# A change to a kernel

A Trainium2 kernel in Tile for eight cores. Each change is traced through the code before it is run; then its result is given, and at the end why.

## The inputs

From the reference program:

~~~python
kernel_name = 'mk_adaln_d1_jaxref_r4_b24731'
~~~

The reference program's inputs, by name, type and shape, before any split over the cores:

~~~text
L0_attn_x: bfloat16 [1, 4096, 256]
L0_attn_Wq: bfloat16 [256, 256]
L0_attn_Wk: bfloat16 [256, 256]
L0_attn_Wv: bfloat16 [256, 256]
L0_attn_Wg: bfloat16 [256, 256]
L0_attn_Wgk1: bfloat16 [256, 16]
L0_attn_Wgk2: bfloat16 [16, 256]
L0_attn_bgk2: bfloat16 [256]
L0_attn_gamma: bfloat16 [256]
L0_attn_beta: bfloat16 [256]
L0_attn_Wout: bfloat16 [256, 256]
L0_ffn_W1: bfloat16 [8, 256, 1024]
L0_ffn_b1: bfloat16 [8, 1024]
L0_ffn_W2: bfloat16 [8, 1024, 256]
L0_ffn_b2: bfloat16 [8, 256]
L0_ffn_Wr: bfloat16 [256, 8]
L0_ffn_br: bfloat16 [8]
L0_c: bfloat16 [1, 256]
L0_wmod: bfloat16 [256, 1536]
~~~

## The kernel

This version passes the check below. Parts that the changes do not touch are left out, as marked.

~~~python
import numpy as np
import ml_dtypes
from contextlib import ExitStack
import concourse.bass as bass
import concourse.tile as tile
from concourse import mybir
F32 = mybir.dt.float32
BF = mybir.dt.bfloat16
ACT = mybir.ActivationFunctionType
ALU = mybir.AluOpType
NPBF = ml_dtypes.bfloat16
GROUPS = [list(range(8))]
NOSYNC = mybir.DependencyInfo(mybir.DependencyClass.NoSync, mybir.DependencyReason.DATA)
SYNC = mybir.DependencyInfo(mybir.DependencyClass.Sync, mybir.DependencyReason.DATA)
CAP = 192
# ... lines 16 to 18 left out
def _consts():
    i = np.arange(128)
    ident = np.eye(128)
    causal = (i[:, None] <= i[None, :]).astype(np.float32)
    tri_mid = (causal - 0.5) * (-1.0 / 16)
    strict = (i[:, None] < i[None, :]).astype(np.float32)
    same = (i[:, None] // 16 == i[None, :] // 16).astype(np.float32)
    blk = (i[:, None] // 16 == np.arange(8)[None, :]).astype(np.float32)
    par = ((i[:, None] // 16) % 2 == np.arange(2)[None, :]).astype(np.float32)
# ... lines 28 to 36 left out
    coef = np.broadcast_to((coef * (-1.0 / 16)).reshape(1, 48), (128, 48))
    iota = np.broadcast_to(np.arange(1, CAP + 1)[None, :], (128, CAP))
    up = (np.arange(4)[:, None] // 2 + np.arange(8)[None, :]) % 2 == 0
    sgn = np.broadcast_to(np.where(up, 1.0, -1.0).reshape(1, 32), (128, 32))
    off = np.broadcast_to(np.where(up, 1.0, float(CAP)).reshape(1, 32), (128, 32))
    a = np.concatenate([ident, tri_mid, same, blk, par, vmask, coef], axis=1)
    b = np.concatenate([causal, strict, np.ones((128, 128)), iota, sgn, off], axis=1)
# ... lines 44 to 48 left out
def kernel(tc: tile.TileContext, ins: dict, outs: list) -> None:
# ... lines 50 to 52 left out
    T = x_d.shape[1]
    NT = T // 128
    V, S, G, P, Y = nc.vector, nc.scalar, nc.gpsimd, nc.tensor, nc.sync
# ... lines 56 to 63 left out
    def preload(name):
        p = S.preload_act_table_set(name)
# ... lines 66 to 70 left out
    def act(*a, **k):
        i = S.activation(*a, **k)
        tc.add_manual_dep(i.ins, state["pre"].ins.name, NOSYNC, reason="table order")
        state["since"].append(i)
        return i
    with ExitStack() as es:
        sb = es.enter_context(tc.sbuf_pool(name="sb", bufs=1))
        wk = es.enter_context(tc.sbuf_pool(name="wk", bufs=2))
        ps = es.enter_context(tc.psum_pool(name="ps", bufs=1))
        def pt(shape, dt, name, tag, bufs):
            return ps.tile(shape, dt, name=name, tag=tag, bufs=bufs)
        tr = lambda shape, dt, name: pt(shape, dt, name, "tr", 2)
        mm = lambda shape, dt, name: pt(shape, dt, name, "mm", 2)
        sct = lambda shape, dt, name: pt(shape, dt, name, "sc", 2)
        acct = lambda shape, dt, name: pt(shape, dt, name, "acc", 2)
# ... lines 86 to 92 left out
        S.dma_start(out=c_sb[:], in_=ins["L0_c"][0].rearrange("(k p) -> p k", p=128))
        S.dma_start(out=csta[:], in_=csta_d[:, :])
# ... lines 95 to 99 left out
        S.dma_start(out=wgk1[:], in_=kview("L0_attn_Wgk1"))
        wgk2 = sb.tile([17, 256], BF, name="wgk2")
        G.dma_start(out=wgk2[0:16, :], in_=ins["L0_attn_Wgk2"][:, :])
        G.dma_start(out=wgk2[16:17, :], in_=ins["L0_attn_bgk2"][:].unsqueeze(0))
        wq = sb.tile([128, 2, 256], BF, name="wq")
        wkv = sb.tile([128, 2, 512], BF, name="wkv")
        wg = sb.tile([128, 2, 256], BF, name="wg")
        wo = sb.tile([128, 2, 256], BF, name="wo")
        Y.dma_start(out=wkv[:, :, 0:256], in_=kview("L0_attn_Wk"))
        Y.dma_start(out=wkv[:, :, 256:512], in_=kview("L0_attn_Wv"))
        Y.dma_start(out=wq[:], in_=kview("L0_attn_Wq"))
        rank_sb = sb.tile([128, 2], F32, name="rank_sb")
        Y.dma_start(out=rank_sb[:], in_=rank_d[bass.ds(pid_y, 1), :].broadcast_to([128, 2]))
# ... lines 113 to 116 left out
        Y.dma_start(out=wo[:], in_=kview("L0_attn_Wout"))
# ... lines 118 to 121 left out
        wr = sb.tile([128, 2, 8], BF, name="wr")
        Y.dma_start(out=wr[:], in_=kview("L0_ffn_Wr"))
# ... lines 124 to 127 left out
        w1 = [sb.tile([128, 2, 1024], BF, name=f"w1_{e}") for e in range(8)]
        w2 = [sb.tile([128, 8, 256], BF, name=f"w2_{e}") for e in range(8)]
        def load_expert(e):
            a = Y.dma_start(out=w1[e][:], in_=ins["L0_ffn_W1"][e].rearrange("(k p) n -> p k n", p=128))
            b = Y.dma_start(out=w2[e][:], in_=ins["L0_ffn_W2"][e].rearrange("(b p) n -> p b n", p=128))
# ... lines 133 to 141 left out
        ident = cut(csta, 128)
        tri_mid = cut(csta, 128)
        same = cut(csta, 128)
# ... lines 145 to 150 left out
        strict = cut(cstb, 128)
        onesm = cut(cstb, 128)
        iota = cut(cstb, CAP)
        sgn = cut(cstb, 32)
        off = cut(cstb, 32)
        ENG = mybir.EngineType
        es.enter_context(manual := ExitStack())
        manual.enter_context(tc.manual_schedule(engines={ENG.PE, ENG.DVE, ENG.Activation, ENG.Pool}))
# ... lines 159 to 164 left out
        z1T = sb.tile([17, T], BF, name="z1T")
        G.memset(z1T[:], 1.0)
        R = sb.tile([128, 2, 13, 16], BF, name="R")
        G.memset(R[:], 0.0)
        st_in = sb.tile([128, 264], F32, name="st_in")
        G.memset(st_in[:], 0.0)
        lt = sb.tile([128, NT, 32], F32, name="lt")
        G.memset(lt[:], 0.0)
        onesf = sb.tile([128, 128], F32, name="onesf")
        G.memset(onesf[:], 1.0)
        Pms = [sb.tile([128, NT, 2, CAP], BF, name=f"Pm{i}") for i in range(2)]
        Pws = [sb.tile([128, NT, 2, CAP], BF, name=f"Pw{i}") for i in range(2)]
        for t in Pms + Pws:
            G.memset(t[:], 0.0)
        wps = acct([128, 512], F32, "wps")
        def spin(n, w=512):
            for i in range(n):
                P.matmul(wps[:, 0:w], warm[:, 0:128], warm[:, 0:w], start=True, stop=True)
        spin(9)
        def stats(xin, mv):
            st = wk.tile([128, 6], F32, name="st", bufs=4)
            V.bn_stats(st[:], xin)
            V.bn_aggr(mv, st[:])
        def rstd(var, rs):
            act(rs, var, ACT.Ln, bias=eps[:])
            act(rs, rs, ACT.Exp, scale=-0.5)
        mv1 = sb.tile([128, NT, 2], F32, name="mv1")
        rs1 = sb.tile([128, NT], F32, name="rs1")
        sc = sb.tile([128, 2], F32, name="sc")
        act(sc[:], c_sb[:], ACT.Exp, scale=-1.0)
        st1 = sb.tile([128, NT, 6], F32, name="st1")
        V.bn_stats(st1[:, 0, :], x_sb[:, 0, :])
        V.bn_stats(st1[:, 1, :], x_sb[:, 1, :])
        V.bn_stats(st1[:, 2, :], x_sb[:, 2, :])
        V.tensor_scalar(sc[:], sc[:], 1.0, None, ALU.add)
        V.bn_stats(st1[:, 3, :], x_sb[:, 3, :])
        V.reciprocal(sc[:], sc[:])
        for j in range(NT):
            V.bn_aggr(mv1[:, j, :], st1[:, j, :])
        scb = sb.tile([128, 2], BF, name="scb")
        V.tensor_tensor(scb[:], sc[:], c_sb[:], ALU.mult)
        rstd(mv1[:, :, 1], rs1[:])
        preload("softplus")
        xn = sb.tile([128, NT, 256], BF, name="xn")
        def ln_apply(j):
            V.tensor_scalar(xn[:, j, :], x_sb[:, j, :], mv1[:, j, 0:1], rs1[:, j : j + 1], ALU.subtract, ALU.mult)
        def mod_mm(offs):
            mp = tr([128, 2 * len(offs)], F32, "mp")
            for vi, o_ in enumerate(offs):
                for b in range(2):
                    for k in range(2):
                        P.matmul(mp[:, vi * 2 + b : vi * 2 + b + 1], wmod[:, k, o_ + b * 128 : o_ + b * 128 + 128],
                                 scb[:, k : k + 1], start=(k == 0), stop=(k == 1))
            return mp
        def tpose(g):
            tp = tr([128, 2, 2, 128], BF, "tp")
            for i in range(2):
                for k in range(2):
                    P.transpose(tp[:, k, i, :], xn[:, 2 * g + i, k * 128 : k * 128 + 128], ident)
            return tp
        mp = mod_mm((0, 256))
        hT = sb.tile([128, 2, T], BF, name="hT")
        m1 = sb.tile([128, 4], F32, name="m1")
        def h_evac(g, k, tp):
            ts = slice(g * 256, g * 256 + 256)
            if k == 0:
                V.tensor_scalar(hT[:, 0, ts], tp[:, 0].rearrange("p i t -> p (i t)"), m1[:, 2:3], m1[:, 0:1], ALU.mult, ALU.add)
            else:
                S.activation(hT[:, 1, ts], tp[:, 1].rearrange("p i t -> p (i t)"), ACT.Identity, scale=m1[:, 3:4], bias=m1[:, 1:2])
        z1p = mm([16, T], F32, "z1p")
        def z1(g):
            ts = slice(g * 256, g * 256 + 256)
            for k in (0, 1):
                P.matmul(z1p[:, ts], wgk1[:, k, :], hT[:, k, ts], start=(k == 0), stop=(k == 1))
            V.tensor_copy(z1T[0:16, ts], z1p[:, ts])
        def z2(g):
            zp = sct([128, 2, 256], F32, "zp")
            for i in range(2):
                P.matmul(zp[:, i, :], z1T[:, (g * 2 + i) * 128 : (g * 2 + i + 1) * 128], wgk2[:], start=True, stop=True)
            return zp
        def kv_proj(g, w0, tag):
            kp = tag([128, 2, 256], F32, "kp")
            for i in range(2):
                j = g * 2 + i
# ... lines 249 to 285 stand in the diff
            gp = sct([128, 2, 256], F32, "gp")
# ... lines 287 to 362 stand in the diff
        V.tensor_copy(pay[:, 0:32].rearrange("p (b v) -> p b v", b=2), pre[:, :, :, NT - 1])
        every = sb.tile([128, 8, 64], F32, name="every")
        with tc.collective(replica_groups=GROUPS, shared_outs=[every[:]], sems=1) as cc:
            (recv,) = cc.sems
            inc = cc.remote_dma_broadcast_einops(every[:], pay[:], remote_sem=recv, repeat="R p f -> S p R f")
            cc.wait_inc(recv, inc, acquire=[every[:]])
        lt_i = V.tensor_tensor(lt[:, 1:NT, :].rearrange("p c (b v) -> p b v c", b=2), pre[:, :, :, 0 : NT - 1],
                               Ds[:, :, 9:12, :].rearrange("p b c v -> p b v c"), ALU.mult)
# ... lines 371 to 389 stand in the diff
            r0 = qd * 32
            sps = sct([128, 2, 2, 128], F32, "sps")
            for b in range(2):
                P.matmul(sps[:, b].rearrange("p a t -> p (a t)"), kT[r0 : r0 + 32, b, j * 128 : j * 128 + 128],
                         qE[r0 : r0 + 32, b, j, :, :].rearrange("p a t -> p (a t)"), start=True, stop=True)
            sv = sps[:].rearrange("p b a t -> p (b a) t")
            if qd % 2 == 1:
                raw = wk.tile([128, 4, 128], BF, name="raw", bufs=3)
                S.copy(raw[:], sv)
                G.affine_select(A[:, j, qd], raw[:], [[0, 4], [1, 128]], ALU.is_ge, 0.0, base=0, channel_multiplier=-1)
            else:
                V.tensor_tensor(A[:, j, qd], sv, causal.unsqueeze(1).broadcast_to([128, 4, 128]), ALU.mult)
        def av(j):
            for qd in range(4):
                for b in range(2):
                    for a in range(2):
# ... lines 406 to 456 stand in the diff
        def expand(j, eng):
# ... lines 458 to 478 stand in the diff
        x2 = sb.tile([128, NT, 256], F32, name="x2")
        xn2 = sb.tile([128, NT, 256], BF, name="xn2")
        scs = sb.tile([128, NT, 8], F32, name="scs")
        mx = sb.tile([128, NT, 8], F32, name="mx")
        M = sb.tile([128, NT, 8], BF, name="M")
        Msg = sb.tile([128, NT, 8], BF, name="Msg")
        mv2 = sb.tile([128, NT, 2, 2], F32, name="mv2")
        rs2 = sb.tile([128, NT, 2], F32, name="rs2")
        nm2 = sb.tile([128, NT], F32, name="nm2")
        C = [dict() for _ in range(NT)]
        def s_state(j):
            if j == 1:
                score(2, 2)
                score(2, 3)
                expand(2, V)
                expand(3, G)
            if j == 2:
                av(2)
                for qd in range(4):
                    score(3, qd)
            if j == 3:
                av(3)
            for b in range(2):
                for a in range(2):
                    P.matmul(ops[j // 2][:, j % 2, b * 128 : b * 128 + 128], qE[:, b, j, a, :],
                             Sm[:, j, b].rearrange("p h v -> p (h v)"), start=False, stop=(j % 2 == 1 and b == 1 and a == 1),
                             skip_group_check=True)
        def s_o(j):
            o = wk.tile([128, 256], F32, name="o")
            V.scalar_tensor_tensor(o[:], Ep[:, j, :], 1e30, ops[j // 2][:, j % 2, :], ALU.min, ALU.mult)
            C[j]["o"] = o
            stats(o[:], mv2[:, j, 0, :])
            rstd(mv2[:, j, 0, 1:2], rs2[:, j, 0:1])
        def s_on(j):
            on = wk.tile([128, 256], BF, name="on")
            V.tensor_scalar(on[:], C[j]["o"][:], mv2[:, j, 0, 0:1], rs2[:, j, 0:1], ALU.subtract, ALU.mult)
            op2 = tr([128, 2, 128], BF, "op2")
            for k in range(2):
                P.transpose(op2[:, k, :], on[:, k * 128 : k * 128 + 128], ident)
            C[j]["op2"] = op2
        def s_y(j):
# ... lines 520 to 528 stand in the diff
        def s_st2(j):
            stats(C[j]["pr"][:], mv2[:, j, 1, :])
            rstd(mv2[:, j, 1, 1:2], rs2[:, j, 1:2])
        def s_xn2(j):
            V.tensor_scalar(nm2[:, j : j + 1], mv2[:, j, 1, 0:1], rs2[:, j, 1:2], -1.0, ALU.mult, ALU.mult)
            S.activation(xn2[:, j, :], C[j]["pr"][:], ACT.Identity, scale=rs2[:, j, 1:2], bias=nm2[:, j : j + 1])
            S.copy(x2[:, j, :], C[j]["pr"][:])
            hp2 = tr([128, 2, 128], BF, "hp2")
            for k in range(2):
                P.transpose(hp2[:, k, :], xn2[:, j, k * 128 : k * 128 + 128], ident)
            C[j]["hp2"] = hp2
        def s_rt(j):
            x2T = wk.tile([128, 2, 128], BF, name="x2T")
            S.copy(x2T[:], C[j]["hp2"][:])
            scp = tr([128, 8], F32, "scp")
            for i in range(2):
                for k in range(2):
                    P.matmul(scp[:], x2T[:, k, :], wr2[:, i, k, :], start=(i == 0 and k == 0), stop=False)
            for i in range(2):
# ... lines 548 to 557 stand in the diff
            brp = tr([1, 8], F32, "brp")
            for k in range(2):
                for i in range(2):
                    P.matmul(brp[:], sbc[:, i, k : k + 1], wr[:, k, :], start=(k == 0 and i == 0), stop=False)
            P.matmul(brp[:], ones[:, 0:1], br[:], start=False, stop=True)
            V.tensor_copy(brf[:, 0, :], brp[:])
            V.tensor_tensor(brf[:, 1, :], brp[:], brf[:, 0, :], ALU.subtract)
        brf = sb.tile([1, 2, 8], BF, name="brf")
        stages = [s_state, s_o, s_on, s_y, s_st2, s_xn2, s_rt, s_m]
        for step in range(len(stages) + NT - 1):
            if step == 5:
                router_bias()
            for j in range(NT):
# ... lines 571 to 593 stand in the diff
        def build(pr_, a):
# ... lines 595 to 638 stand in the diff
        wT = sb.tile([8, NT, 128], BF, name="wT")
# ... lines 640 to 684 stand in the diff
        with tc.collective(replica_groups=GROUPS, shared_outs=[allf[:]], sems=1) as cc:
            (recv,) = cc.sems
            inc = cc.remote_dma_broadcast_einops(allf[:], fin[:].rearrange("p j d -> p (j d)"), remote_sem=recv,
                                                 repeat="R p f -> S p R f")
            cc.wait_inc(recv, inc, acquire=[allf[:]])
        ov = out[0].rearrange("(r j p) d -> p (r j) d", p=128, j=NT)
        Y.dma_start(out=ov, in_=allf[:].rearrange("p r (j d) -> p (r j) d", d=256))
~~~

## The check

Each version is built for the chip and then run in the instruction-level simulator with its race detector on. The run must end, and the outputs must be finite and agree with the reference within bounds. A version can fail by a data race, a semaphore race, a deadlock, NaN or inf, wrong values, a read of memory that it has not written, or a refusal by the build. The simulator fills memory that was never written with NaN and refuses most reads of bytes that still belong to an earlier tile. Tile gives a tile its slot at its first write; tiles of one tag take their slots in the order in which the code first writes them, while other ready work may be reordered; a deadlock over slots is found when the kernel is built.

## Change 1, to the kernel above

~~~diff
--- before.py
+++ after.py
@@ -249,37 +249,34 @@
                 for k in range(2):
                     P.matmul(kp[:, i, :], hT[:, k, j * 128 : j * 128 + 128], wkv[:, k, w0 : w0 + 256], start=(k == 0), stop=(k == 1))
             return kp
-        ln_apply(0)
-        ln_apply(1)
+        tps = []
+        for j in range(NT):
+            ln_apply(j)
+            if j % 2 == 1:
+                tps.append(tpose(j // 2))
         V.tensor_copy(m1[:, 0:2], mp[:, 0:2])
         V.tensor_scalar(m1[:, 2:4], mp[:, 2:4], 1.0, None, ALU.add)
-        tp0 = tpose(0)
-        ln_apply(2)
-        h_evac(0, 0, tp0)
-        h_evac(0, 1, tp0)
-        ln_apply(3)
+        for g in range(2):
+            h_evac(g, 0, tps[g])
+            h_evac(g, 1, tps[g])
+        sp = sb.tile([128, NT, 256], BF, name="sp")
         z1(0)
-        tp1 = tpose(1)
-        h_evac(1, 0, tp1)
-        h_evac(1, 1, tp1)
-        spin(2, 256)
-        zp0 = z2(0)
         z1(1)
         spin(1, 256)
-        sp = sb.tile([128, NT, 256], BF, name="sp")
+        zp0 = z2(0)
         act(sp[:, 0:2, :], zp0[:], ACT.Softplus, scale=-1.0)
-        kp0 = kv_proj(0, 0, mm)
         zp1 = z2(1)
         act(sp[:, 2:4, :], zp1[:], ACT.Softplus, scale=-1.0)
         preload("natural_log_exp_and_others")
+        kp0 = kv_proj(0, 0, mm)
         k_sb = sb.tile([128, NT, 256], BF, name="k_sb")
-        V.tensor_copy(k_sb[:, 0:2, :], kp0[:])
         par = sb.tile([128, 2], F32, name="par")
         V.tensor_copy(par[:], par_b)
         blkf = sb.tile([128, 8], F32, name="blkf")
         V.tensor_copy(blkf[:], blk)
         vmf = sb.tile([128, 16], F32, name="vmf")
         V.tensor_copy(vmf[:], vmask)
+        V.tensor_copy(k_sb[:, 0:2, :], kp0[:])
         Ep = sb.tile([128, NT, 256], F32, name="Ep")
         vb = sb.tile([128, NT, 256], BF, name="vb")
         def cum(g):
@@ -287,76 +284,63 @@
             for i in range(2):
                 P.matmul(gp[:, i, :], tri_mid, sp[:, g * 2 + i, :], start=True, stop=True)
             return gp
-        vp0 = kv_proj(0, 256, acct)
+        gp0 = cum(0)
         kp1 = kv_proj(1, 0, mm)
-        gp0 = cum(0)
+        V.tensor_copy(k_sb[:, 2:4, :], kp1[:])
         gp1 = cum(1)
-        V.tensor_copy(k_sb[:, 2:4, :], kp1[:])
         tcol = tr([128, 2, 12], F32, "tcol")
         for b in range(2):
             for j in range(NT):
                 P.matmul(tcol[:, b, :], sp[:, j, b * 128 : b * 128 + 128], coef[:, j * 12 : j * 12 + 12],
                          start=(j == 0), stop=(j == NT - 1))
+        vp0 = kv_proj(0, 256, acct)
+        vp1 = kv_proj(1, 256, acct)
         ecol = sb.tile([128, 2, 12], F32, name="ecol")
-        vp1 = kv_proj(1, 256, acct)
-        mp = mod_mm((768, 1024, 512, 1280))
         act(ecol[:], tcol[:], ACT.Exp)
         Em0 = wk.tile([128, 2, 256], F32, name="Em")
         act(Em0[:], gp0[:], ACT.Exp, scale=-1.0)
         Em1 = wk.tile([128, 2, 256], F32, name="Em")
         act(Em1[:], gp1[:], ACT.Exp, scale=-1.0)
-        m2 = sb.tile([128, 8], F32, name="m2")
-        V.tensor_copy(m2[:, 0:2], mp[:, 0:2])
-        V.tensor_scalar(m2[:, 2:4], mp[:, 2:4], 1.0, None, ALU.add)
-        V.tensor_copy(m2[:, 4:8], mp[:, 4:8])
-        g1 = sb.tile([128, 4], F32, name="g1")
-        V.tensor_scalar(g1[:], m2[:, 4:8], 0.0, 2.0, ALU.is_ge, ALU.mult)
-        gq = sb.tile([128, 4], F32, name="gq")
-        V.scalar_tensor_tensor(gq[:], m2[:, 4:8], -1.0, m2[:, 4:8], ALU.mult, ALU.max)
-        V.scalar_tensor_tensor(vb[:, 0:2, :], Em0[:], 1e30, vp0[:], ALU.min, ALU.mult)
         G.tensor_tensor(R[:, :, 1:13, :], ecol[:].unsqueeze(3).broadcast_to([128, 2, 12, 16]),
                         vmf[:].unsqueeze(1).unsqueeze(1).broadcast_to([128, 2, 12, 16]), ALU.mult)
+        V.scalar_tensor_tensor(vb[:, 0:2, :], Em0[:], 1e30, vp0[:], ALU.min, ALU.mult)
         V.scalar_tensor_tensor(vb[:, 2:4, :], Em1[:], 1e30, vp1[:], ALU.min, ALU.mult)
         kT = sb.tile([128, 2, T], BF, name="kT")
+        qT = sb.tile([128, 2, T], BF, name="qT")
         qE = sb.tile([128, 2, NT, 2, 128], BF, name="qE")
-        def kT_proj(b):
+        def kq_proj(w_ap, dst):
             kp2 = mm([128, T], F32, "kp2")
             for k in range(2):
-                P.matmul(kp2[:], wkv[:, k, b * 128 : b * 128 + 128], hT[:, k, :], start=(k == 0), stop=(k == 1))
-            S.copy(kT[:, b, :], kp2[:])
-        def q_proj(b):
-            qp = mm([128, T], F32, "qp")
-            for k in range(2):
-                P.matmul(qp[:], wq[:, k, b * 128 : b * 128 + 128], hT[:, k, :], start=(k == 0), stop=(k == 1))
-            return qp[:].rearrange("p (j t) -> p j t", t=128)
-        kT_proj(0)
-        qv0 = q_proj(0)
+                P.matmul(kp2[:], w_ap(k), hT[:, k, :], start=(k == 0), stop=(k == 1))
+            S.copy(dst, kp2[:])
+        kq_proj(lambda k: wkv[:, k, 0:128], kT[:, 0, :])
+        Dc = mm([128, 2, 13, 16], F32, "Dc")
         kvp = tr([128, NT, 2, 2, 16], F32, "kvp")
         for j in range(NT):
+            if j == 2:
+                P.matmul(Dc[:].rearrange("p b c v -> p (b c v)"), same, R[:].rearrange("p b c v -> p (b c v)"), start=True, stop=True)
             for b in range(2):
                 for qd in range(4):
                     c0 = b * 128 + qd * 32
                     P.matmul(kvp[qd * 32 : qd * 32 + 32, j, b].rearrange("p a v -> p (a v)"), k_sb[:, j, c0 : c0 + 32],
                              vb[:, j, c0 : c0 + 32], start=True, stop=True)
+        Ds = sb.tile([128, 2, 13, 16], F32, name="Ds")
+        S.copy(Ds[:], Dc[:])
         act(Ep[:, 0:2, :], gp0[:], ACT.Exp)
         act(Ep[:, 2:4, :], gp1[:], ACT.Exp)
-        Dc = sct([128, 2, 13, 16], F32, "Dc")
-        P.matmul(Dc[:].rearrange("p b c v -> p (b c v)"), same, R[:].rearrange("p b c v -> p (b c v)"), start=True, stop=True)
-        Ds = sb.tile([128, 2, 13, 16], F32, name="Ds")
-        S.copy(Ds[:], Dc[:])
-        S.activation(qE[:, 0, :, 1, :], qv0, ACT.Copy, scale=par[:, 1:2])
-        kT_proj(1)
+        kq_proj(lambda k: wkv[:, k, 128:256], kT[:, 1, :])
+        kq_proj(lambda k: wq[:, k, 0:128], qT[:, 0, :])
+        kq_proj(lambda k: wq[:, k, 128:256], qT[:, 1, :])
         pay = sb.tile([128, 64], F32, name="pay")
         kve = sb.tile([128, NT, 2, 16], F32, name="kve")
         V.tensor_scalar(kve[:], kvp[:, :, :, 0, :], par[:, 0:1], None, ALU.mult)
-        V.tensor_scalar(gq[:], gq[:], 0.25, None, ALU.max)
+        d0 = sb.tile([128, 2, 16, NT], F32, name="d0")
+        V.tensor_copy(d0[:], Ds[:, :, 0:4, :].rearrange("p b c v -> p b v c"))
         kvx = sb.tile([128, NT, 2, 16], F32, name="kvx")
         V.scalar_tensor_tensor(kvx[:], kvp[:, :, :, 1, :], par[:, 1:2], kve[:], ALU.mult, ALU.add)
-        d0 = sb.tile([128, 2, 16, NT], F32, name="d0")
-        V.tensor_copy(d0[:], Ds[:, :, 0:4, :].rearrange("p b c v -> p b v c"))
+        V.tensor_scalar(pay[:, 32:64].rearrange("p (b v) -> p b v", b=2), Ds[:, :, 12, :], rank_sb[:, 0:1], None, ALU.mult)
         d1 = sb.tile([128, 2, 16, NT], F32, name="d1")
         V.tensor_tensor(d1[:], kvx[:].rearrange("p j b v -> p b v j"), Ds[:, :, 8:12, :].rearrange("p b c v -> p b v c"), ALU.mult)
-        V.tensor_scalar(pay[:, 32:64].rearrange("p (b v) -> p b v", b=2), Ds[:, :, 12, :], rank_sb[:, 0:1], None, ALU.mult)
         pre = sb.tile([128, 2, 16, NT], F32, name="pre")
         V.tensor_tensor_scan(pre[:].rearrange("p b v c -> p (b v c)"), d0[:].rearrange("p b v c -> p (b v c)"),
                              d1[:].rearrange("p b v c -> p (b v c)"), 0.0, ALU.mult, ALU.add)
@@ -371,19 +355,10 @@
         for e in range(EARLY, 8):
             for d in load_expert(e):
                 tc.add_manual_dep(d.ins, lt_i.ins.name, SYNC, reason="weights after the state exchange")
-        wrf = sb.tile([128, 2, 8], F32, name="wrf")
-        wr2 = sb.tile([128, 2, 2, 8], BF, name="wr2")
-        for k in range(2):
-            G.tensor_scalar(wrf[:, k, :], wr[:, k, :], m2[:, 2 + k : 3 + k], None, ALU.mult)
-        G.tensor_copy(wr2[:, 0], wrf[:])
-        G.tensor_tensor(wr2[:, 1], wrf[:], wr2[:, 0], ALU.subtract)
-        sbc = sb.tile([128, 2, 2], BF, name="sbc")
-        G.tensor_copy(sbc[:, 0, :], m2[:, 0:2])
-        G.tensor_tensor(sbc[:, 1, :], m2[:, 0:2], sbc[:, 0, :], ALU.subtract)
-        V.tensor_scalar(qE[:, 0, :, 0, :], qv0, par[:, 0:1], None, ALU.mult)
-        qv1 = q_proj(1)
-        S.activation(qE[:, 1, :, 1, :], qv1, ACT.Copy, scale=par[:, 1:2])
-        V.tensor_scalar(qE[:, 1, :, 0, :], qv1, par[:, 0:1], None, ALU.mult)
+        for b in range(2):
+            qv = qT[:, b, :].rearrange("p (j t) -> p j t", t=128)
+            for a in range(2):
+                V.tensor_scalar(qE[:, b, :, a, :], qv, par[:, a : a + 1], None, ALU.mult)
         A = sb.tile([128, NT, 4, 4, 128], BF, name="A", tag="big")
         ops = [acct([128, 2, 256], F32, f"op{g}") for g in range(NT // 2)]
         def score(j, qd):
@@ -406,51 +381,63 @@
                         h = b * 8 + qd * 2 + a
                         P.matmul(ops[j // 2][:, j % 2, h * 16 : h * 16 + 16], A[:, j, qd, b * 2 + a, :], vb[:, j, h * 16 : h * 16 + 16],
                                  start=(j % 2 == 0 and qd == 0 and b == 0 and a == 0), stop=False, skip_group_check=True)
-        V.scalar_tensor_tensor(g1[:], g1[:], -1.0, gq[:], ALU.add, ALU.mult)
-        cols = sb.tile([128, 68], F32, name="cols")
-        ug = sb.tile([128, 2, T], BF, name="ug")
-        ub = sb.tile([128, 2, T], BF, name="ub")
-        gpps, ths = [], []
+        mp = mod_mm((768, 1024, 512, 1280))
+        m2 = sb.tile([128, 8], F32, name="m2")
+        V.tensor_copy(m2[:], mp[:])
+        V.tensor_scalar(m2[:, 2:4], m2[:, 2:4], 1.0, None, ALU.add)
+        g1 = sb.tile([128, 4], F32, name="g1")
+        V.tensor_scalar(g1[:], m2[:, 4:8], 0.0, 2.0, ALU.is_ge, ALU.mult)
+        gq = sb.tile([128, 4], F32, name="gq")
+        V.scalar_tensor_tensor(gq[:], m2[:, 4:8], -1.0, m2[:, 4:8], ALU.mult, ALU.max)
+        ths, gbf = [], []
+        gpps = []
         for b in range(2):
             gpp = mm([128, T], F32, "gpp")
             for k in range(2):
                 P.matmul(gpp[:], wg[:, k, b * 128 : b * 128 + 128], hT[:, k, :], start=(k == 0), stop=(k == 1))
-            th = wk.tile([128, T], F32, name="th")
-            act(th[:], gpp[:], ACT.Exp, scale=-1.0)
             gpps.append(gpp)
-            ths.append(th)
         score(0, 0)
         score(0, 1)
+        for b in range(2):
+            th = wk.tile([128, T], F32, name="th")
+            act(th[:], gpps[b][:], ACT.Exp, scale=-1.0)
+            gc = wk.tile([128, T], BF, name="gc")
+            S.copy(gc[:], gpps[b][:])
+            ths.append(th)
+            gbf.append(gc)
+        V.tensor_scalar(gq[:], gq[:], 0.25, None, ALU.max)
+        V.scalar_tensor_tensor(g1[:], g1[:], -1.0, gq[:], ALU.add, ALU.mult)
+        dgf = sb.tile([128, 4, 128], F32, name="dgf")
+        for i in range(4):
+            G.tensor_scalar(dgf[:, i, :], ident, g1[:, i : i + 1], None, ALU.mult)
+        score(0, 2)
+        score(0, 3)
+        cols = sb.tile([128, 68], F32, name="cols")
         cp = tr([128, 68], BF, "cp")
         P.transpose(cp[:], rows[:], ident[0:68, 0:68])
         V.tensor_copy(cols[:], cp[:])
-        for b in range(2):
-            V.tensor_scalar(ths[b][:], ths[b][:], 1e30, None, ALU.min)
-        score(0, 2)
-        for b in range(2):
-            act(ths[b][:], ths[b][:], ACT.Ln, bias=1.0)
-        score(0, 3)
-        for b in range(2):
-            act(ths[b][:], ths[b][:], ACT.Exp, scale=-1.0)
+        gbp = tr([128, 512], F32, "gbp")
+        P.matmul(gbp[:], onesf[:], dgf[:].rearrange("p i f -> p (i f)"), start=True, stop=True)
         evt = sb.tile([128, 64, 8], F32, name="evt")
         V.tensor_copy(evt[:], every[:].rearrange("p r c -> p c r"))
         ef = evt[:].rearrange("p c r -> p (c r)")
-        dgf = sb.tile([128, 4, 128], F32, name="dgf")
-        for i in range(2):
-            V.tensor_scalar(dgf[:, i, :], ident, g1[:, i : i + 1], None, ALU.mult)
         V.tensor_tensor_scan(st_in[:, 1:257], ef[:, 256:512], ef[:, 0:256], 0.0, ALU.mult, ALU.add)
-        for i in range(2, 4):
-            V.tensor_scalar(dgf[:, i, :], ident, g1[:, i : i + 1], None, ALU.mult)
+        for b in range(2):
+            V.tensor_scalar(ths[b][:], ths[b][:], 1e30, None, ALU.min)
         sS = sb.tile([128, 32], F32, name="sS")
         V.tensor_scalar(sS[:].unsqueeze(2), st_in[:, 0:256].rearrange("p (v r) -> p v r", r=8)[:, :, bass.ds(pid_v, 1)],
                         rank_sb[:, 0:1], None, ALU.mult)
         score(1, 0)
         score(1, 1)
+        gab = sb.tile([128, 2, 256], F32, name="gab")
+        S.copy(gab[:].rearrange("p i f -> p (i f)"), gbp[:])
+        gb_b = gab[:, 1, :]
+        for b in range(2):
+            act(ths[b][:], ths[b][:], ACT.Ln, bias=1.0)
         sd = sb.tile([128, NT, 32], F32, name="sd")
         V.tensor_tensor(sd[:].rearrange("p c (b v) -> p c b v", b=2), Ds[:, :, 4:8, :].rearrange("p b c v -> p c b v"),
                         sS[:].rearrange("p (b v) -> p b v", b=2).unsqueeze(1).broadcast_to([128, NT, 2, 16]), ALU.mult)
-        gbp = tr([128, 512], F32, "gbp")
-        P.matmul(gbp[:], onesf[:], dgf[:].rearrange("p i f -> p (i f)"), start=True, stop=True)
+        score(1, 2)
         V.tensor_tensor(sd[:], sd[:], lt[:], ALU.add)
         Sm = sb.tile([128, NT, 2, 8, 16], BF, name="Sm")
         blk_b = blkf[:].unsqueeze(1).unsqueeze(3).broadcast_to([128, 2, 8, 16])
@@ -458,21 +445,22 @@
             eng.tensor_tensor(Sm[:, j], sd[:, j, :].rearrange("p (b v) -> p b v", b=2).unsqueeze(2).broadcast_to([128, 2, 8, 16]),
                               blk_b, ALU.mult)
         av(0)
-        score(1, 2)
+        score(1, 3)
+        wga = sb.tile([128, 2, 256], BF, name="wga")
+        for k in range(2):
+            G.tensor_tensor(wga[:, k, :], wo[:, k, :], gab[:, 0, :], ALU.mult)
         expand(0, V)
-        gab = sb.tile([128, 2, 256], F32, name="gab")
-        S.copy(gab[:].rearrange("p i f -> p (i f)"), gbp[:])
-        gb_b = gab[:, 1, :]
-        score(1, 3)
+        expand(1, G)
+        sg = sb.tile([128, 2, T], BF, name="sg")
+        for b in range(2):
+            sig = wk.tile([128, T], BF, name="sig")
+            act(sig[:], ths[b][:], ACT.Exp, scale=-1.0)
+            V.tensor_tensor(sg[:, b, :], sig[:], gbf[b][:], ALU.mult)
         wos = sb.tile([128, 2, 256], BF, name="wos")
+        wob = sb.tile([128, 2, 256], BF, name="wob")
         for k in range(2):
-            G.tensor_tensor(wos[:, k, :], wo[:, k, :], gab[:, 0, :], ALU.mult)
-        expand(1, G)
-        for b in range(2):
-            sg = wk.tile([128, T], BF, name="sg")
-            V.tensor_tensor(sg[:], ths[b][:], gpps[b][:], ALU.mult)
-            V.tensor_scalar(ug[:, b, :], sg[:], cols[:, 64 + b : 65 + b], None, ALU.mult)
-            V.tensor_scalar(ub[:, b, :], sg[:], cols[:, 66 + b : 67 + b], None, ALU.mult)
+            S.activation(wos[:, k, :], wga[:, k, :], ACT.Copy, scale=cols[:, 64 + k : 65 + k])
+            S.activation(wob[:, k, :], wga[:, k, :], ACT.Copy, scale=cols[:, 66 + k : 67 + k])
         score(2, 0)
         score(2, 1)
         av(1)
@@ -520,9 +508,9 @@
             pr = (mm if j % 2 == 0 else sct)([128, 256], F32, "pr")
             P.matmul(pr[:], ident, x_sb[:, j, :], start=True, stop=False)
             for k in range(2):
-                P.matmul(pr[:], ub[:, k, j * 128 : j * 128 + 128], wos[:, k, :], start=False, stop=False)
+                P.matmul(pr[:], sg[:, k, j * 128 : j * 128 + 128], wob[:, k, :], start=False, stop=False)
             yT = wk.tile([128, 2, 128], BF, name="yT")
-            V.tensor_tensor(yT[:], C[j]["op2"][:], ug[:, :, j * 128 : j * 128 + 128], ALU.mult)
+            V.tensor_tensor(yT[:], C[j]["op2"][:], sg[:, :, j * 128 : j * 128 + 128], ALU.mult)
             for k in range(2):
                 P.matmul(pr[:], yT[:, k, :], wos[:, k, :], start=False, stop=(k == 1))
             C[j]["pr"] = pr
@@ -548,10 +536,17 @@
                 P.matmul(scp[:], ones[:], brf[:, i, :], start=False, stop=(i == 1))
             C[j]["scp"] = scp
         def s_m(j):
+            V.max(mx[:, j, :], C[j]["scp"][:])
             V.tensor_copy(scs[:, j, :], C[j]["scp"][:])
-            V.max(mx[:, j, :], scs[:, j, :])
-            V.scalar_tensor_tensor(Msg[:, j, :], scs[:, j, :], mx[:, j, 1:2], sgn[:, j * 8 : j * 8 + 8], ALU.is_ge, ALU.mult)
-            V.tensor_scalar(M[:, j, :], scs[:, j, :], mx[:, j, 1:2], None, ALU.is_ge)
+        wrf = sb.tile([128, 2, 8], F32, name="wrf")
+        wr2 = sb.tile([128, 2, 2, 8], BF, name="wr2")
+        for k in range(2):
+            G.tensor_scalar(wrf[:, k, :], wr[:, k, :], m2[:, 2 + k : 3 + k], None, ALU.mult)
+        G.tensor_copy(wr2[:, 0], wrf[:])
+        G.tensor_tensor(wr2[:, 1], wrf[:], wr2[:, 0], ALU.subtract)
+        sbc = sb.tile([128, 2, 2], BF, name="sbc")
+        G.tensor_copy(sbc[:, 0, :], m2[:, 0:2])
+        G.tensor_tensor(sbc[:, 1, :], m2[:, 0:2], sbc[:, 0, :], ALU.subtract)
         b2g = sb.tile([8, 256], BF, name="b2g")
         G.tensor_tensor(b2g[:], b2[:], gab[0:8, 1, :], ALU.mult)
         def router_bias():
@@ -571,23 +566,24 @@
                 if 0 <= step - j < len(stages):
                     stages[step - j](j)
         preload("gelu_apprx_tanh_and_others")
+        V.tensor_tensor(M[:], scs[:], mx[:, :, 1:2].broadcast_to([128, NT, 8]), ALU.is_ge)
+        V.tensor_tensor(Msg[:], M[:], sgn.rearrange("p (j e) -> p j e", j=NT), ALU.mult)
+        tot = tr([128, 4, 8], F32, "tot")
+        P.matmul(tot[:, 0:2, :], strict, M[:, 2:4, :], start=True, stop=False, skip_group_check=True)
+        P.matmul(tot[:, 1, :], onesm, M[:, 2, :], start=False, stop=False, skip_group_check=True)
+        for j in range(2):
+            P.matmul(tot[:, 0:2, :], onesm, M[:, j : j + 1, :].broadcast_to([128, 2, 8]), start=False, stop=False, skip_group_check=True)
         pos = tr([128, NT, 8], F32, "pos")
         pf = pos[:].rearrange("p j e -> p (j e)")
         P.matmul(pf, strict, Msg[:].rearrange("p j e -> p (j e)"), start=True, stop=False, skip_group_check=True)
         P.matmul(pf, ident, off, start=False, stop=False, skip_group_check=True)
         for h in range(2):
             P.matmul(pos[:, 2 * h + 1, :], onesm, Msg[:, 2 * h, :], start=False, stop=(h == 1), skip_group_check=True)
-        tot = tr([128, 4, 8], F32, "tot")
-        P.matmul(tot[:, 0:2, :], strict, M[:, 2:4, :], start=True, stop=False, skip_group_check=True)
-        P.matmul(tot[:, 1, :], onesm, M[:, 2, :], start=False, stop=False, skip_group_check=True)
-        for j in range(2):
-            P.matmul(tot[:, 0:2, :], onesm, M[:, j : j + 1, :].broadcast_to([128, 2, 8]), start=False, stop=False, skip_group_check=True)
         Mv = sb.tile([128, NT, 8], F32, name="Mv")
         G.tensor_copy(Mv[:, 0:2, :], M[:, 0:2, :])
         V.scalar_tensor_tensor(Mv[:, 2:4, :], tot[:, 0:2, :], float(CAP), M[:, 2:4, :], ALU.is_lt, ALU.mult)
         q1 = sb.tile([128, NT, 8], F32, name="q1")
         V.tensor_tensor(q1[:], pos[:], Mv[:], ALU.mult)
-        manual.close()
         def win(j, a):
             o_ = 0 if (j // 2 + a) % 2 == 0 else CAP - WIN
             return slice(o_, o_ + WIN)
@@ -595,44 +591,94 @@
             for j in range(NT):
                 e = pr_ * 2 + a
                 V.tensor_scalar(Pms[pr_ % 2][:, j, a, win(j, a)], iota[:, win(j, a)], q1[:, j, e : e + 1], None, ALU.is_equal)
+        def build_w(pr_, a):
+            for j in range(NT):
+                e = pr_ * 2 + a
+                V.tensor_scalar(Pws[pr_ % 2][:, j, a, win(j, a)], iota[:, win(j, a)], q1[:, j, e : e + 1], wgt[:, j, e : e + 1],
+                                ALU.is_equal, ALU.mult)
+        hgs, hids, PTs, ys = {}, {}, {}, {}
         def gather(pr_, a):
             hgp = tr([128, 2, CAP], F32, "hgp")
             for k in range(2):
                 for j in range(NT):
                     P.matmul(hgp[:, k, win(j, a)], xn2[:, j, k * 128 : k * 128 + 128], Pms[pr_ % 2][:, j, a, win(j, a)],
                              start=(j == 0), stop=(j == NT - 1), skip_group_check=True)
-            hg = wk.tile([128, 2, CAP], BF, name="hg")
+            hg = wk.tile([128, 2, CAP], BF, name="hg", bufs=3)
             V.tensor_scalar(hg[:, 0, :], hgp[:, 0, :], m2[:, 2:3], m2[:, 0:1], ALU.mult, ALU.add)
-            S.activation(hg[:, 1, :], hgp[:, 1, :], ACT.Identity, scale=m2[:, 3:4], bias=m2[:, 1:2])
-            return hg
-        def expert_up(e, hg):
-            hid = wk.tile([128, 8, CAP], BF, name="hid", bufs=3)
-            for b in range(0, 8, 2):
-                hp = mm([128, 2, CAP], F32, "hp")
-                for i in range(2):
-                    for k in range(2):
-                        P.matmul(hp[:, i, :], w1[e][:, k, (b + i) * 128 : (b + i + 1) * 128], hg[:, k, :], start=(k == 0), stop=(k == 1))
-                for i in range(2):
-                    act(hid[:, b + i, :], hp[:, i, :], ACT.Gelu_apprx_tanh, bias=cols[:, e * 8 + b + i : e * 8 + b + i + 1])
-            return hid
+            if pr_ == 0:
+                S.activation(hg[:, 1, :], hgp[:, 1, :], ACT.Identity, scale=m2[:, 3:4], bias=m2[:, 1:2])
+            else:
+                V.tensor_scalar(hg[:, 1, :], hgp[:, 1, :], m2[:, 3:4], m2[:, 1:2], ALU.mult, ALU.add)
+            hgs[pr_ * 2 + a] = hg
+        def up(e, b):
+            if b == 0:
+                hids[e] = wk.tile([128, 8, CAP], BF, name="hid", bufs=4)
+            hg, hid = hgs[e], hids[e]
+            hp = mm([128, 2, CAP], F32, "hp")
+            for i in range(2):
+                for k in range(2):
+                    P.matmul(hp[:, i, :], w1[e][:, k, (b + i) * 128 : (b + i + 1) * 128], hg[:, k, :], start=(k == 0), stop=(k == 1))
+            for i in range(2):
+                act(hid[:, b + i, :], hp[:, i, :], ACT.Gelu_apprx_tanh, bias=cols[:, e * 8 + b + i : e * 8 + b + i + 1])
+        def rows_of(s):
+            return range(2, 4) if s == 1 else range(NT)
+        def ptrans(pr_, s):
+            Pf = Pws[pr_ % 2][:].rearrange("p j a c -> p j (a c)")
+            ptp = tr([128, NT, 128], BF, "ptp")
+            for j in rows_of(s):
+                P.transpose(ptp[:, j, :], Pf[:, j, s * 128 : s * 128 + 128], ident)
+            PT = wk.tile([128, NT, 128], BF, name="PT", bufs=4)
+            jl = slice(rows_of(s)[0], NT)
+            V.tensor_copy(PT[:, jl, :], ptp[:, jl, :])
+            PTs[s] = PT
+        def down(pr_, s):
+            e0 = pr_ * 2
+            yp = sct([128, 256], F32, "yp")
+            if s == 1:
+                for a in range(2):
+                    for b in range(8):
+                        P.matmul(yp[a * 64 : a * 64 + 64, :], hids[e0 + a][:, b, 128 - a * 128 : 192 - a * 128], w2[e0 + a][:, b, :],
+                                 start=(b == 0), stop=(b == 7))
+            else:
+                a, c0 = (0, 0) if s == 0 else (1, 64)
+                for b in range(8):
+                    P.matmul(yp[:], hids[e0 + a][:, b, c0 : c0 + 128], w2[e0 + a][:, b, :], start=(b == 0), stop=(b == 7))
+            y = wk.tile([128, 256], BF, name="y", bufs=3)
+            V.tensor_tensor(y[:], yp[:], gb_b, ALU.mult)
+            ys[s] = y
+        def scatter(pr_, s):
+            for j in rows_of(s):
+                last = pr_ == 3 and ((j < 2 and s == 2) or (j >= 2 and s == 1))
+                P.matmul(accs[j // 2][:, j % 2, :], PTs[s][:, j, :], ys[s][:], start=False, stop=last, skip_group_check=True)
         build(0, 0)
-        hg0 = gather(0, 0)
+        gather(0, 0)
         build(0, 1)
-        hg1 = gather(0, 1)
         dlt = sb.tile([128, NT, 1], F32, name="dlt")
         V.tensor_tensor(dlt[:], mx[:, :, 0:1], mx[:, :, 1:2], ALU.subtract)
         act(dlt[:], dlt[:], ACT.Tanh, scale=0.5)
+        up(0, 0)
+        gather(0, 1)
         wA = sb.tile([128, NT, 2], F32, name="wA")
         V.tensor_scalar(wA[:, :, 0:1], dlt[:], 0.5, 0.5, ALU.mult, ALU.add)
         V.tensor_scalar(wA[:, :, 1:2], dlt[:], -0.5, 0.5, ALU.mult, ALU.add)
         top1 = sb.tile([128, NT, 8], F32, name="top1")
         V.tensor_tensor(top1[:], scs[:], mx[:, :, 0:1].broadcast_to([128, NT, 8]), ALU.is_ge)
+        up(0, 2)
         w_t = sb.tile([128, NT, 8], F32, name="w_t")
         V.tensor_tensor(w_t[:], M[:], top1[:], ALU.subtract)
         V.tensor_tensor(w_t[:], w_t[:], wA[:, :, 1:2].broadcast_to([128, NT, 8]), ALU.mult)
         V.tensor_tensor(top1[:], top1[:], wA[:, :, 0:1].broadcast_to([128, NT, 8]), ALU.mult)
+        wgt = sb.tile([128, NT, 8], F32, name="wgt")
+        V.tensor_tensor(wgt[:], w_t[:], top1[:], ALU.add)
         wbf = sb.tile([128, NT, 8], BF, name="wbf")
-        V.tensor_tensor(wbf[:], w_t[:], top1[:], ALU.add)
+        V.tensor_copy(wbf[:], wgt[:])
+        build_w(0, 0)
+        build(1, 0)
+        up(0, 4)
+        gather(1, 0)
+        up(0, 6)
+        build_w(0, 1)
+        build(1, 1)
         wTp = sct([8, NT, 128], BF, "wTp")
         for j in range(NT):
             P.transpose(wTp[:, j, :], wbf[:, j, :], ident)
@@ -640,45 +686,49 @@
         V.tensor_copy(wT[:], wTp[:])
         accs = [acct([128, 2, 256], F32, f"acc{i}") for i in range(2)]
         fin = sb.tile([128, NT, 256], BF, name="fin")
+        up(1, 0)
         for j in range(NT):
             P.matmul(accs[j // 2][:, j % 2, :], wT[:, j, :], b2g[:], start=(j % 2 == 0), stop=False, skip_group_check=True)
+        up(1, 2)
+        ptrans(0, 0)
+        up(1, 4)
+        ptrans(0, 2)
+        gather(1, 1)
+        up(1, 6)
         for pr_ in range(4):
-            if pr_ > 0:
-                build(pr_, 0)
-                hg0 = gather(pr_, 0)
-                build(pr_, 1)
-                hg1 = gather(pr_, 1)
-            hids = [expert_up(pr_ * 2, hg0), expert_up(pr_ * 2 + 1, hg1)]
-            Pp, Pw = Pms[pr_ % 2], Pws[pr_ % 2]
-            for j in range(NT):
-                for a in range(2):
-                    e = pr_ * 2 + a
-                    G.tensor_scalar(Pw[:, j, a, win(j, a)], Pp[:, j, a, win(j, a)], wbf[:, j, e : e + 1], None, ALU.mult)
-            Pf = Pw[:].rearrange("p j a c -> p j (a c)")
-            for s in (0, 2, 1):
-                js = range(2, 4) if s == 1 else range(NT)
-                ptp = tr([128, NT, 128], BF, "ptp")
-                for j in js:
-                    P.transpose(ptp[:, j, :], Pf[:, j, s * 128 : s * 128 + 128], ident)
-                PT = wk.tile([128, NT, 128], BF, name="PT")
-                jl = slice(js[0], NT)
-                V.tensor_copy(PT[:, jl, :], ptp[:, jl, :])
-                yp = sct([128, 256], F32, "yp")
-                for b in range(8):
-                    if s == 0:
-                        P.matmul(yp[:], hids[0][:, b, 0:128], w2[pr_ * 2][:, b, :], start=(b == 0), stop=(b == 7))
-                    elif s == 2:
-                        P.matmul(yp[:], hids[1][:, b, 64:192], w2[pr_ * 2 + 1][:, b, :], start=(b == 0), stop=(b == 7))
-                if s == 1:
-                    for a in range(2):
-                        for b in range(8):
-                            P.matmul(yp[a * 64 : a * 64 + 64, :], hids[a][:, b, 128 - a * 128 : 192 - a * 128], w2[pr_ * 2 + a][:, b, :],
-                                     start=(b == 0), stop=(b == 7))
-                y = wk.tile([128, 256], BF, name="y")
-                V.tensor_tensor(y[:], yp[:], gb_b, ALU.mult)
-                for j in js:
-                    last = pr_ == 3 and ((j < 2 and s == 2) or (j >= 2 and s == 1))
-                    P.matmul(accs[j // 2][:, j % 2, :], PT[:, j, :], y[:], start=False, stop=last, skip_group_check=True)
+            e1 = pr_ * 2 + 2
+            U = (lambda i: up(e1 + i // 4, (i % 4) * 2)) if pr_ < 3 else (lambda i: None)
+            more = pr_ < 2
+            U(0)
+            down(pr_, 0)
+            U(1)
+            ptrans(pr_, 1)
+            if more:
+                build(pr_ + 2, 0)
+            U(2)
+            down(pr_, 2)
+            scatter(pr_, 0)
+            U(3)
+            if more:
+                gather(pr_ + 2, 0)
+                build(pr_ + 2, 1)
+            U(4)
+            scatter(pr_, 2)
+            if pr_ < 3:
+                build_w(pr_ + 1, 0)
+                build_w(pr_ + 1, 1)
+            U(5)
+            down(pr_, 1)
+            U(6)
+            if pr_ < 3:
+                ptrans(pr_ + 1, 0)
+            if more:
+                gather(pr_ + 2, 1)
+            U(7)
+            scatter(pr_, 1)
+            if pr_ < 3:
+                ptrans(pr_ + 1, 2)
+        manual.close()
         for i in range(2):
             V.tensor_tensor(fin[:, i * 2 : i * 2 + 2, :], accs[i][:], x2[:, i * 2 : i * 2 + 2, :], ALU.add)
         allf = sb.tile([128, 8, NT * 256], BF, name="allf", tag="big")
~~~

### Trace

1. Inventory, in diff order.
 - H1: `ln_apply`/`tpose` become a loop before the `m1` copies. Spins are cut. `kp0`, the `k_sb` copy and `sp` move. Tags tr, mm, sc.
 - H2: `vp0` moves after `tcol`. `mod_mm` for `m2` leaves. `kq_proj` adds `qT`. `Dc` moves from sc to mm, amid the `kvp` matmuls.
 - H3: the `wrf`/`wr2`/`sbc` block leaves, and `qE` comes from `qT` on DVE.
 - H4: second `mod_mm`, `m2`, `gc`, `dgf` on Pool, `gbp` earlier.
 - H5: `wga`, `wos`, `wob`, `sig`, `sg` replace `ug`/`ub`.
 - H6: `s_y` uses `sg` and `wob`. `V.max` reads PSUM. `wrf`/`wr2`/`sbc` return on Pool.
 - H7: `M`/`Msg` are batched, and `tot` precedes `pos`.
 - H8: the expert phase is pipelined by hand, `manual.close()` goes after it, and hg is 3, hid 4, PT 4, y 3 slots.

2. H1, tag tr (two slots). First writes: `mp`, `tp` for g=0, `tp` for g=1. The third needs `mp` released, yet its readers `V.tensor_copy(m1[:, 0:2], mp[:, 0:2])` and the `m1[:, 2:4]` line stand later in the code. Is that a cycle? The DVE order is four `ln_apply`, then both `m1` lines. None of them needs `tpose(1)`: `ln_apply` needs `mv1`, `rs1`, `x_sb`, and `m1` needs only `mp`. PE waits for DVE and DVE goes on. The same kind of forward wait appears in the stages at step 6, where `hp2` of j=1 waits for DVE's read of `op2` of j=3. It closes because the per-engine order has no cycle.

3. H1/H2, other tags.
 - mm: `z1p`, `kp0`, `kp1` (after `z1T` is copied), `kp2` for kT0 (after `kp0` is copied), `Dc` (after `kp1` is copied), kT1, q0, q1. Each predecessor's reader stands earlier.
 - sc: `zp0`, `zp1`, `gp0`, `gp1`. Softplus reads each `zp` first. The first `sps` needs `Em0` and the first `Ep` done, both earlier on ScalarE.
 - acc: `wps`, `vp0`, `vp1`, `op0`, `op1`. The last `spin(1, 256)` precedes `vp1`, and the `vb` lines precede `av(0)`.
 - tr: `tcol` after `h_evac`, then `kvp`. All close.

4. `Dc` stands between `kvp` trips j=1 and j=2. Can its start flag clear `kvp` bits? The Trainium skill's PSUM page limits the clear to the bank of the output. `Dc` takes 1664 bytes in its own bank, and every `kvp` matmul is a complete group. `Dc` needs `R` from Pool, which needs `ecol`, `vmf` and the early memset. No loop.

5. H3: `qT[:, b]` is written by `S.copy(dst, kp2[:])` for b=0 and 1 and then read by DVE into all four `qE[:, b, :, a, :]`. Every slice that `score` and `s_state` read is written. `par` is an fp32 pointer scalar.

6. H4: tr goes `kvp`, `mp`, `cp`, `gbp`. `mp` reuses `tcol`'s slot after `ecol`, `cp` follows the `kve`/`kvx` reads, and `gbp` follows the `m2` copy. `m2` gets all eight columns, then `m2[:, 2:4]` gains 1, as before. Does Pool's `dgf` block PE at `gbp`? Pool waits for `g1` from DVE, which comes after `score(0,0)`'s multiply and needs only `m2`. PE has issued those scores by then. No cycle. `dgf` reads only SBUF, so Pool is legal there.

7. H5 algebra. Formerly yT held op2 times sg times cols[64+b], against `wo*gab`. Now the factor lies on the contracted partition row of `wos`, with the same index k. `wob` takes 66+k likewise. `wga` is written on Pool before its ScalarE readers, and `cols` by DVE. The sigmoid is still min, Ln, Exp, now rounded to bf16 in `sig`, while `gc` holds bf16 gate values. Is that a fault? It adds a few bf16 roundings, which can shift a close routing choice. Nothing printed gives the bounds, so a small risk stays.

8. H6: `wr2` and `sbc` now come after `m2` and before the stage loop, so `router_bias` (step 5) and `s_rt` find them written. `V.max` has one PSUM input of eight values. `mx` equals the earlier result, because `scs` is an fp32 copy. `M[:]` and `Msg[:]` cover all j, and both precede `tot` and `pos`. `tot` writes only 0:2 and only 0:2 is read.

9. H8, tiles in order. Does any first write need a later reader?
 - hg (3): e=0, 1, 2, then e=3 replaces e=0 after `up(0,6)`. e=4 comes after pr_=0's `U(3)` and replaces e=1, whose last read was `up(1,6)`. e=5, after `U(6)`, replaces e=2 (`U(3)`). Middle trip pr_=1: e=6 replaces e=3, e=7 replaces e=4. Last trip: none.
 - hid (4): pr_=1 `U(0)` starts e=4 in e=0's slot after `down(0,1)`. `U(4)` starts e=5 in e=1's. pr_=2 repeats with 6 and 7. pr_=3's `U` does nothing.
 - PT (4): (0,0), (0,2), (0,1), (1,0), then (1,2) replaces (0,0) after `scatter(0,0)`. (1,1) replaces (0,2), and (2,0) replaces (0,1) after `scatter(0,1)`.
 - `PTs[0]` is overwritten after `scatter(pr_, 0)`, `PTs[2]` after `scatter(pr_, 2)`, and `PTs[1]` after the previous `scatter(.,1)`. `ys` likewise.
 - tr, mm and sc readers follow their writers at once. No deadlock.

10. Buffer parity. `build(pr_ + 2, .)` overwrites `Pms[pr_ % 2]` after both gathers of pr_. `build_w(pr_ + 1, .)` overwrites `Pws` after all three `ptrans` of pr_-1. The windows do not depend on pr_, so columns outside stay at the memset zeros. `wgt` is assigned before the first `build_w`. For s=1 only rows 2:4 of `ptp`/`PT` are written and read. `last` still marks the final matmuls: for j<2 `scatter(3,2)`, for j>=2 `scatter(3,1)`.

11. Space, per partition. Growth is about 8.4 KiB, so a sum is due. Unseen tiles are inferred from use (bf16 `x_sb` 2048, `wmod` 6144, `warm` 1024).
 - Weights w1/w2 65536; inputs, constants and other early weights about 18200.
 - z1T to Pws 16224.
 - mv1 to qE 22964, Ds to every 6528, big 16384.
 - dgf to sg 14224, x2 to fin 11144.
 - The sb sum is about 171004 to 171204.
 - wk: st 96, Em 4096, th 4096, raw 3072, gc 2048, sig 2048, o 2048, on/yT/x2T 3072, hg 2304, hid 12288, PT 4096, y 1536: 40800.

 The total is about 212004, with some 350 of padding. The Trainium skill's SBUF page leaves about 208 KiB. It fits by roughly 0.5 KiB, on inferred sizes, so a build refusal stays possible.

12. PSUM stays at 2+2+2+2 banks. `allf` shares tag "big" with `A`, whose last reader is `av(3)`, long before. The collective lines are unchanged.

13. Weighing. No cycle, unwritten read or unordered pair was found. The remaining risks are the tight space sum first, then the added rounding. The riskiest new access is `tpose(1)` taking `mp`'s slot, closed by `V.tensor_copy(m1[:, 0:2], mp[:, 0:2])` not depending on it. The forecast is a pass.

Verdict before the run: it passes the check (chance of passing: 76 in 100).

### Result

The version passed the check.

## Why change 1 passed

A near version deadlocked:

~~~text
concourse.bass_interp.DeadlockException: Deadlock detected!
Tile Dc_334 (needed by I-352, InstMatmult from kernel.py::321) is waiting for a slot of tag 'sc' of pool 'ps' (bufs=2); all of that tag's slots are held by gp_287, gp_296.
If the tiles on a line above must be live at the same time, raise bufs= for their tag or give some of them another tag.
Core 0, ins I-353, InstMatmult from kernel.py::325 deadlocked waiting for instruction I-352, InstMatmult from kernel.py::321 to start in instruction I-353
Core 0, ins I-354, InstMatmult from kernel.py::325 deadlocked waiting for instruction I-353, InstMatmult from kernel.py::325 to start in instruction I-354
[cut]
~~~

From that version to this one:

~~~diff
--- before.py
+++ after.py
@@ -315,5 +315,5 @@
             S.copy(dst, kp2[:])
         kq_proj(lambda k: wkv[:, k, 0:128], kT[:, 0, :])
-        Dc = sct([128, 2, 13, 16], F32, "Dc")
+        Dc = mm([128, 2, 13, 16], F32, "Dc")
         kvp = tr([128, NT, 2, 2, 16], F32, "kvp")
         for j in range(NT):
~~~

The easiest place to break was the new place of `Dc`: its matmul stands on PE between `kvp` trips 1 and 2, and `S.copy(Ds[:], Dc[:])` now stands on ScalarE before both `act(Ep[...], gp..., ACT.Exp)` lines, the last readers of `gp0` and `gp1`.

With `sct`, `Dc` needs one of the two sc slots. The message says `gp_287` and `gp_296` hold both, and that I-353 and I-354 wait in line behind I-352. The code gives the rest of the ring: the slots free only after the `Ep` reads, which stand behind the `Ds` copy in the order held by `tc.manual_schedule`, and that copy needs `Dc`. The lines of the message printed here show only the PE side; the ScalarE link is read from the order of the code.

`Dc = mm([128, 2, 13, 16], F32, "Dc")` removes the ring. The mm tiles before it are `z1p`, `kp0`, `kp1` and kT0's `kp2`; with two slots `Dc` takes `kp1`'s, freed by `V.tensor_copy(k_sb[:, 2:4, :], kp1[:])`, which precedes `vb` on DVE and waits for none of this.

The kernel before the change kept `Dc` in sc safely, because both `Ep` lines stood ahead of `Dc`. The deciding rule comes from the message and the code: a slot must not wait for a reader that is queued behind the new tile's own reader.

On a chip. No chip run of this version is shown, and a pass in the simulator leaves that open.

The trace in hindsight. The forecast was right. Step 3 decided it: it places `Dc` in mm "after `kp1` is copied" and keeps `gp0`, `gp1` in sc.

Step 11 is false in "Growth is about 8.4 KiB": the added tiles and slots total 16768 bytes and the removed `ug`, `ub` and wk `sg` 6144, so growth is 10624 bytes, 10.4 KiB. Its "mv1 to qE 22964" is 22900 for that range; the other 64 bytes are `m2`, `g1` and `gq`. Its "dgf to sg 14224" is 12176 for that range; the other 2048 bytes are `wos` and `wob`, which stand after `sg`. The total of 212004 stands.

Step 11 rested on inferred sizes of left-out tiles. The pass settles that the tiles fit and, for step 7, that the added bf16 roundings stay within the bounds.

To carry over. When a PSUM tile's write and evacuation move ahead of other reads on a manually ordered engine, check that the slot it takes is freed by readers that stand before that evacuation, tag by tag.
